# Layer-0 input product rebuilt as wide matmuls plus PE transposes, rank offset moved from the activation bias into the counts, and PE work interleaved in passes A and B

A Trainium2 kernel in raw Bass, reviewed for correctness before it was run.

## The reference

~~~python
import numpy as np
import jax
import jax.numpy as jnp
def _softmax(x, axis=-1):
    return jax.nn.softmax(x, axis=axis)
def _gelu(x):
    return jax.nn.gelu(x, approximate=True)
def _silu(x):
    return jax.nn.silu(x)
def _sigmoid(x):
    return jax.nn.sigmoid(x)
def _layernorm(x, axis=-1, eps=1e-05):
    m = jnp.mean(x, axis=axis, keepdims=True)
    v = jnp.var(x, axis=axis, keepdims=True)
    return (x - m) / jnp.sqrt(v + eps)
def _scatter_add(tgt, idx, src, axis=0):
    return tgt.at[idx].add(src)
def _segment_sum(src, seg, n):
    return jax.ops.segment_sum(src, seg, n)
kernel_name = 'mk_adj_resnorm_d2_adj_r2_c6b4b3'
def setup_inputs(seed: int=0):
    np.random.seed(seed)
    _w = jnp.asarray
    def _rec_inputs():
        import jax
        import jax.numpy as jnp
        _gk = jax.random.key(seed)
        x = 0.0001732 + 1 * jax.random.normal(jax.random.fold_in(_gk, 1), (5120, 64), jnp.float32)
        _a = jax.random.bernoulli(jax.random.fold_in(_gk, 2), 0.0015625, (5120, 5120))
        _af = _a.astype(jnp.float32)
        _af = _af * jax.random.uniform(jax.random.fold_in(_gk, 3), (5120, 5120), jnp.float32, 0.05, 0.02)
        adj = _af
        return (x, adj)
    x, adj = _rec_inputs()
    def _L0_gnn_setup():
        import jax, jax.numpy as jnp
        import numpy as np
        N_USERS = 2048
        N_ITEMS = 3072
        EMB = 64
        LN_EPS = 1e-05
        key = jax.random.key(seed)
        ks = jax.random.split(key, 10)
        N = N_USERS + N_ITEMS
        ego = jax.random.normal(ks[0], (N, EMB), jnp.float32)
        adj = (jax.random.uniform(ks[1], (N, N), jnp.float32) < 0.01).astype(jnp.float32) * 0.02
        xav = float(np.sqrt(6.0 / (EMB + EMB)))
        W_u = jax.random.uniform(ks[2], (EMB, EMB), jnp.float32, -xav, xav)
        W_i = jax.random.uniform(ks[3], (EMB, EMB), jnp.float32, -xav, xav)
        diag_u = jax.random.uniform(ks[4], (N_USERS,), jnp.float32, 0.99, 1.01)
        diag_i = jax.random.uniform(ks[5], (N_ITEMS,), jnp.float32, 0.99, 1.01)
        par_u = jax.random.uniform(ks[6], (2,), jnp.float32, 0.0, 0.99)
        par_i = jax.random.uniform(ks[7], (2,), jnp.float32, 0.0, 0.99)
        ln_gamma = jnp.ones((EMB,), jnp.float32)
        ln_beta = jnp.zeros((EMB,), jnp.float32)
        return {'ego_embeddings': ego, 'adj': adj, 'W_u': W_u, 'diag_u': diag_u, 'par_u': par_u, 'W_i': W_i, 'diag_i': diag_i, 'par_i': par_i, 'ln_gamma': ln_gamma, 'ln_beta': ln_beta}
    _L0_gnn_all = _L0_gnn_setup()
    _L0_gnn_in = {k: v for k, v in _L0_gnn_all.items() if k in ('W_u', 'diag_u', 'par_u', 'W_i', 'diag_i', 'par_i', 'ln_gamma', 'ln_beta')}
    del _L0_gnn_all
    def _L1_gnn_setup():
        import jax, jax.numpy as jnp
        import numpy as np
        N, D_IN, D_OUT = (4096, 64, 64)
        MAX_NEIGH = 100
        DECAY = 0.5
        key = jax.random.key(seed)
        k1, k2, k3, k4 = jax.random.split(key, 4)
        stdv = 1.0 / np.sqrt(D_OUT)
        inputs = {'input': jax.random.normal(k1, (N, D_IN), dtype=jnp.float32), 'adj': jax.random.randint(k2, (N, N), 0, 2).astype(jnp.float32), 'weight': jax.random.uniform(k3, (D_IN, D_OUT), minval=-stdv, maxval=stdv, dtype=jnp.float32), 'bias': jax.random.uniform(k4, (D_OUT,), minval=-stdv, maxval=stdv, dtype=jnp.float32)}
        return inputs
    _L1_gnn_all = _L1_gnn_setup()
    _L1_gnn_in = {k: v for k, v in _L1_gnn_all.items() if k in ('weight', 'bias')}
    del _L1_gnn_all
    return {'x': x, 'adj': adj, 'L0_gnn_W_u': _L0_gnn_in['W_u'], 'L0_gnn_diag_u': _L0_gnn_in['diag_u'], 'L0_gnn_par_u': _L0_gnn_in['par_u'], 'L0_gnn_W_i': _L0_gnn_in['W_i'], 'L0_gnn_diag_i': _L0_gnn_in['diag_i'], 'L0_gnn_par_i': _L0_gnn_in['par_i'], 'L0_gnn_ln_gamma': _L0_gnn_in['ln_gamma'], 'L0_gnn_ln_beta': _L0_gnn_in['ln_beta'], 'L1_gnn_weight': _L1_gnn_in['weight'], 'L1_gnn_bias': _L1_gnn_in['bias']}
def reference(x, adj, L0_gnn_W_u, L0_gnn_diag_u, L0_gnn_par_u, L0_gnn_W_i, L0_gnn_diag_i, L0_gnn_par_i, L0_gnn_ln_gamma, L0_gnn_ln_beta, L1_gnn_weight, L1_gnn_bias):
    import jax
    import jax.numpy as jnp
    def _L0_gnn_ref(ego_embeddings, adj, W_u, diag_u, par_u, W_i, diag_i, par_i, ln_gamma, ln_beta):
        import jax, jax.numpy as jnp
        import numpy as np
        N_USERS = 2048
        N_ITEMS = 3072
        EMB = 64
        LN_EPS = 1e-05
        nu = diag_u.shape[0]
        res = ego_embeddings
        ego_u = ego_embeddings[:nu]
        ego_i = ego_embeddings[nu:]
        u = par_u[0] * par_u[1] * (diag_u[:, None] * ego_u @ W_u) + ego_u
        i = par_i[0] * par_i[1] * (diag_i[:, None] * ego_i @ W_i) + ego_i
        e = jnp.concatenate([u, i], axis=0)
        h = adj @ (adj.T @ e)
        mu = jnp.mean(h, axis=-1, keepdims=True)
        var = jnp.var(h, axis=-1, keepdims=True)
        out = (h - mu) * jax.lax.rsqrt(var + LN_EPS) * ln_gamma + ln_beta + res
        return out
    def _L1_gnn_ref(input, adj, weight, bias):
        import jax, jax.numpy as jnp
        import numpy as np
        N, D_IN, D_OUT = (4096, 64, 64)
        MAX_NEIGH = 100
        DECAY = 0.5
        support = input @ weight
        mask = (adj != 0).astype(support.dtype)
        rank = jnp.cumsum(mask, axis=1)
        deg = rank[:, -1:]
        k = jnp.minimum(deg, float(MAX_NEIGH))
        pos = rank - (deg - k)
        w = mask * jnp.where(pos > 0, DECAY ** (k - pos), 0.0)
        out = w @ support + bias
        return out
    x = _layernorm(x + _L0_gnn_ref(x, adj, L0_gnn_W_u, L0_gnn_diag_u, L0_gnn_par_u, L0_gnn_W_i, L0_gnn_diag_i, L0_gnn_par_i, L0_gnn_ln_gamma, L0_gnn_ln_beta), axis=-1)
    x = _layernorm(x + _L1_gnn_ref(x, adj, L1_gnn_weight, L1_gnn_bias), axis=-1)
    return x
_drawn_inputs = setup_inputs
def setup_inputs(seed=0):
    import zlib
    import numpy as np
    out = dict(_drawn_inputs(seed))
    spreads = {'L0_gnn_ln_gamma': (1.0, 0.2), 'L0_gnn_ln_beta': (0.0, 0.1)}
    factors = {'L0_gnn_diag_u': 8.0, 'L0_gnn_W_i': 5.84, 'L0_gnn_diag_i': 8.0}
    for name, (base, spread) in spreads.items():
        noise = np.random.default_rng([zlib.crc32(name.encode()), seed]).standard_normal(out[name].shape)
        drawn = base * np.exp(spread * noise) if base else spread * noise
        out[name] = jnp.asarray(drawn.astype(out[name].dtype))
    for name, factor in factors.items():
        out[name] = (out[name] * factor).astype(out[name].dtype)
    return out
~~~

## The kernel before

This version passed the check below.

~~~python
from contextlib import ExitStack
import concourse.bass as bass
from concourse import mybir
F32 = mybir.dt.float32
BF16 = mybir.dt.bfloat16
U8 = mybir.dt.uint8
U16 = mybir.dt.uint16
ALU = mybir.AluOpType
ACT = mybir.ActivationFunctionType
AX = mybir.AxisListType.X
P = 128
N = 5120
D = 64
N_USERS = 2048
MAX_NEIGH = 100
LN_EPS = 1e-5
BLOCKS = N // P
CHUNK = 512
CHUNKS = N // CHUNK
PER_CHUNK = CHUNK // P
UNIT = 5
UNITS = BLOCKS // UNIT
WIDE = UNIT * CHUNK
RING = 4
A_TILES = BLOCKS * CHUNKS // UNIT
RESIDENT = 5
PAIRS = BLOCKS // 2
TURNED = 4
TURNS = WIDE // P // TURNED
HALF = CHUNK // 2
RANKS = 2 * UNIT
UNSCALE = float(2 ** (127 - MAX_NEIGH))
BIG = 128.0
SHIFT = MAX_NEIGH + 1 - BIG
FULL = CHUNKS - RESIDENT
CONSTS = 14
NORM_STEPS = 20
LAST_STEPS = 8
def adjacency_layers(
    nc, x_rows, x_cols, adj_rows, adj_cols, w_layer0, w_layer1, per_node, rows_rep, pars_rep, out
):
    w_spill = nc.dram_tensor("w_spill", [FULL, UNITS, P, WIDE], U8, kind="Internal").ap()
    ctx = ExitStack()
    with ctx:
        def sb(name, shape, dt):
            return ctx.enter_context(nc.sbuf_tensor(name, shape, dt))
        def sem(name):
            return ctx.enter_context(nc.semaphore(name))
        adj = sb("adj", [P, RING, WIDE], F32)
        halves = sb("halves", [P, 4, WIDE], BF16)
        w_bytes = sb("w_bytes", [P, PAIRS * BLOCKS * P], U8)
        stage = sb("stage", [P, 2, WIDE], U8)
        X = sb("X", [P, BLOCKS, D], F32)
        hi_mid = sb("hi_mid", [P, BLOCKS, 2 * D], BF16)
        low = sb("low", [P, BLOCKS, D], BF16)
        t = sb("t", [P, BLOCKS, D], F32)
        e_now = sb("e_now", [P, 2, D], F32)
        hT = sb("hT", [P, CHUNK], F32)
        norm = [sb(f"norm{i}", [P, PER_CHUNK, D], F32) for i in range(2)]
        sums = sb("sums", [P, 2, PER_CHUNK], F32)
        rstd = sb("rstd", [P, 2, PER_CHUNK], F32)
        ident = sb("ident", [P, P], F32)
        rank_w = sb("rank_w", [P, P], BF16)
        rest_w = sb("rest_w", [P, P], BF16)
        minus_ident = sb("minus_ident", [P, P], BF16)
        big_ident = sb("big_ident", [P, P], BF16)
        shift = sb("shift", [P, 1], F32)
        nodes = sb("nodes", [P, BLOCKS], F32)
        reps = sb("reps", [P, 3, D], F32)
        pars = sb("pars", [P, 4], F32)
        par_prod = sb("par_prod", [P, 2], F32)
        w1 = sb("w1", [P, D], F32)
        eps = sb("eps", [P, 1], F32)
        xT = w_bytes[0:D, 0:4 * N].bitcast(F32)
        w0 = t[0:D, 0:2, :].rearrange("p two d -> p (two d)")
        e_all = hi_mid[:, :, :].bitcast(F32)
        tT = hi_mid[:, :, :].rearrange("p b d -> p (b d)").bitcast(F32)
        psum = ctx.enter_context(nc.psum_tensor("psum", [P, 8 * CHUNK], F32))
        def bank(b, n=1):
            return psum[:, b * CHUNK:(b + n) * CHUNK]
        H_BANK, TURN_BANK = 5, 6
        def turn_bank(at):
            return 5 + (at % 3 if at < 2 * TURNS - 1 else 1)
        gamma, beta, bias = (reps[:, i, :].unsqueeze(1).to_broadcast([P, PER_CHUNK, D]) for i in range(3))
        inputs_in = sem("inputs_in")
        adj_in = [sem(f"adj_in{s}") for s in range(RING)]
        consts_made = sem("consts_made")
        xw_made = sem("xw_made")
        pars_made = sem("pars_made")
        e_step = sem("e_step")
        e_staged = sem("e_staged")
        tiles_used = sem("tiles_used")
        tT_copied = sem("tT_copied")
        t_turned = sem("t_turned")
        t_made = sem("t_made")
        row_masks = sem("row_masks")
        row_counts = sem("row_counts")
        rows_turned = sem("rows_turned")
        row_bytes = sem("row_bytes")
        masks_made = sem("masks_made")
        ranks_made = sem("ranks_made")
        ranks_out = sem("ranks_out")
        spilled = [sem(f"spilled{i}") for i in range(2)]
        hT_copied = sem("hT_copied")
        h_turned = sem("h_turned")
        norm_step = sem("norm_step")
        std_made = sem("std_made")
        bytes_in = [sem(f"bytes_in{s}") for s in range(RING)]
        w_by_dve = sem("w_by_dve")
        w_by_act = sem("w_by_act")
        w_used = sem("w_used")
        yT_copied = sem("yT_copied")
        o_made = sem("o_made")
        last_step = sem("last_step")
        last_std = sem("last_std")
        stored = sem("stored")
        block = ctx.enter_context(nc.Block())
        def chunk_rows(j):
            return X[:, bass.ds(j * PER_CHUNK, PER_CHUNK), :]
        def unit_at(k):
            return (k + UNITS // 2) % UNITS
        bytes_v = w_bytes[:, :].rearrange("p (q b c) -> p b q c", q=PAIRS, b=BLOCKS)
        def resident_bytes(jc):
            return lambda k: bytes_v[:, unit_at(k) * UNIT:(unit_at(k) + 1) * UNIT, PER_CHUNK * jc:PER_CHUNK * (jc + 1), :]
        def loaded_bytes(i):
            return lambda k: adj[:, 2 * i + k // 4, :].bitcast(U8)[:, k % 4 * WIDE:(k % 4 + 1) * WIDE].rearrange(
                "p (b q c) -> p b q c", b=UNIT, q=PER_CHUNK)
        def weights(k):
            return halves[:, k % 4, :].bitcast(U16).rearrange("p (b q c) -> p b q c", b=UNIT, q=PER_CHUNK)
        def loaded_wait(pair, i):
            def waits(eng, k):
                if k % 4 < 2:
                    eng.wait_ge(bytes_in[2 * i + k // 4], 16 * (pair + 1))
            return waits
        @block.sync
        def _(sp):
            for dst, src in ((xT, x_cols), (w0[:, :], w_layer0), (X[:, :, :], x_rows), (nodes[:, :], per_node),
                             (reps[:, :, :], rows_rep), (pars[:, :], pars_rep), (w1[:, :], w_layer1)):
                sp.dma_start(dst, src).then_inc(inputs_in, 16)
            TILE = P * WIDE
            rows_flat = adj_rows.rearrange("n p c -> (n p c)")
            cols_flat = adj_cols.rearrange("j g p c -> (j g p c)")
            def load_tile(source, at, s):
                sp.dma_start(adj[:, s, :], source[bass.ds(at, TILE)].rearrange("(p c) -> p c", p=P))\
                    .then_inc(adj_in[s], 16)
            for s in range(RING):
                load_tile(rows_flat, s * TILE, s)
            with sp.Fori(1, A_TILES // RING) as turn:
                at = [sp.snap(turn * (RING * TILE) + s * TILE) for s in range(RING)]
                free = [sp.snap(RING * turn + (s - RING + 1)) for s in range(RING)]
                masked = [sp.snap(2 * turn + (s - 1)) for s in range(2)]
                for s in range(RING):
                    sp.wait_ge(tiles_used, free[s])
                    if s < 2:
                        sp.wait_ge(row_masks, masked[s])
                    load_tile(rows_flat, at[s], s)
            sp.wait_ge(row_masks, 2 * PAIRS)
            for g in range(RING):
                sp.wait_ge(tiles_used, A_TILES + g - RING + 1)
                load_tile(cols_flat, g * TILE, g)
            with sp.Fori(1, CHUNKS * UNITS // RING) as turn:
                at = [sp.snap(turn * (RING * TILE) + s * TILE) for s in range(RING)]
                free = [sp.snap(RING * turn + (A_TILES + s - RING + 1)) for s in range(RING)]
                for s in range(RING):
                    sp.wait_ge(tiles_used, free[s])
                    load_tile(cols_flat, at[s], s)
            sp.wait_ge(tiles_used, A_TILES + CHUNKS * UNITS)
            for i in range(2):
                sp.wait_ge(spilled[i], 16 * (CHUNKS - RESIDENT) * UNITS // 2)
            for n in range(2 * (CHUNKS - RESIDENT)):
                s, g = n % RING, 4 - n % 2 * 4
                if n >= RING:
                    converted = (RESIDENT * UNITS + (n - RING + 1) * 4) // 2
                    sp.wait_ge(w_by_dve, converted)
                    sp.wait_ge(w_by_act, converted)
                sp.dma_start(adj[:, s, :].bitcast(U8).rearrange("p (g c) -> p g c", g=4),
                             w_spill[n // 2, g:g + 4, :, :].rearrange("g p c -> p g c")).then_inc(bytes_in[s], 16)
            parts = ((0, CHUNKS - 2), (CHUNKS - 2, CHUNKS))
            for a, b in parts:
                sp.wait_ge(last_step, LAST_STEPS * b)
                rows = slice(a * PER_CHUNK, b * PER_CHUNK)
                sp.dma_start(out[:, rows, :], X[:, rows, :]).then_inc(stored, 16)
            sp.wait_ge(stored, 16 * len(parts))
        @block.gpsimd
        def _(pool):
            for value, tile in ((0.0, ident), (-1.0, rank_w), (0.0, rest_w), (0.0, minus_ident), (0.0, big_ident),
                                (LN_EPS, eps), (SHIFT, shift)):
                nc.gpsimd.memset(tile[:, :], value).then_inc(consts_made, 1)
            pool.wait_ge(consts_made, 7)
            def select(tile, compare, fill):
                nc.gpsimd.affine_select(out=tile[:, :], in_=tile[:, :], compare_op=compare, fill=fill, base=0,
                                        pattern=[[1, P]], channel_multiplier=-1).then_inc(consts_made, 1)
            select(ident, ALU.not_equal, 1.0)
            select(minus_ident, ALU.not_equal, -1.0)
            select(big_ident, ALU.not_equal, BIG)
            select(rank_w, ALU.is_gt, 0.0)
            select(rest_w, ALU.is_ge, -1.0)
            pool.wait_ge(consts_made, 12)
            select(rank_w, ALU.not_equal, BIG - 1.0)
            select(rest_w, ALU.not_equal, -BIG)
            pool.wait_ge(e_step, 12)
            for i in range(2):
                nc.gpsimd.tensor_copy(e_now[:, i, :], e_all[:, PAIRS * i, :]).then_inc(e_staged, 1)
            with pool.Fori(1, PAIRS) as pair:
                for i in range(2):
                    pool.wait_ge(tiles_used, 4 * pair + 2 * i - 2)
                    nc.gpsimd.tensor_copy(
                        e_now[:, i, :].unsqueeze(1), e_all[:, bass.ds(pair + PAIRS * i, 1), :]
                    ).then_inc(e_staged, 1)
        @block.tensor
        def _(pe):
            pe.wait_ge(inputs_in, 16 * 7)
            pe.wait_ge(consts_made, CONSTS)
            for k in range(BLOCKS // 8):
                for i in range(8):
                    b = 8 * k + i
                    w = w0[:, D:2 * D] if b < (N - N_USERS) // P else w0[:, 0:D]
                    last = nc.tensor.matmul(bank(k)[:, i * D:(i + 1) * D], xT[:, b * P:(b + 1) * P], w,
                                            start=True, stop=True)
                last.then_inc(xw_made, 1)
            def tile_times_e(pair, s, first, final):
                i, half = s // 2, s % 2
                if half == 0:
                    pe.wait_ge(e_staged, 2 * pair + i + 1)
                pe.wait_ge(adj_in[s], 16 * (pair + 1))
                for k in range(UNIT):
                    c = half * UNIT + k
                    low_row = c % 2 * D
                    last = nc.tensor.matmul(
                        bank(c // 2)[low_row:low_row + D, :], e_now[:, i, :], adj[:, s, k * CHUNK:(k + 1) * CHUNK],
                        start=first and i == 0, stop=final and i == 1, skip_group_check=True)
                last.then_inc(tiles_used, 1)
            def turn_rows(pair, half, first):
                pe.wait_ge(row_counts, 2 * pair + half + 1)
                for n in range(TURNS):
                    at = half * TURNS + n
                    if not (first and at < 2):
                        pe.wait_ge(row_bytes, 2 * TURNS * pair + at - 1)
                    for b in range(TURNED):
                        cols = slice((TURNED * n + b) * P, (TURNED * n + b + 1) * P)
                        to = bank(turn_bank(at))[:, b * P:(b + 1) * P]
                        nc.tensor.matmul(to, halves[:, 2 + half, cols], minus_ident[:, :], start=True, stop=False)
                        last = nc.tensor.matmul(to, halves[:, half, cols], big_ident[:, :], start=False, stop=True)
                    last.then_inc(rows_turned, 1)
            def pair_a(pair, first, final):
                tile_times_e(pair, 0, first, final)
                if not first:
                    turn_rows(pair - 1, 1, False)
                tile_times_e(pair, 1, first, final)
                tile_times_e(pair, 2, first, final)
                turn_rows(pair, 0, first)
                tile_times_e(pair, 3, first, final)
            pair_a(0, True, False)
            with pe.Fori(1, PAIRS - 1) as pair:
                pair_a(pair, False, False)
            pair_a(PAIRS - 1, False, True)
            turn_rows(PAIRS - 1, 1, False)
            for k in range(CHUNKS // 2):
                pe.wait_ge(tT_copied, k + 1)
                if k == 0:
                    pe.wait_ge(row_bytes, 2 * TURNS * PAIRS)
                if k >= 3:
                    pe.wait_ge(t_made, 2 * (k - 2))
                for q in range(PER_CHUNK):
                    last = nc.tensor.transpose(bank(5 + k % 3)[:, q * P:(q + 1) * P],
                                               tT[:, k * CHUNK + q * P:k * CHUNK + (q + 1) * P], ident[:, :])
                last.then_inc(t_turned, 1)
            pe.wait_ge(t_made, CHUNKS)
            def turn_h(s, first):
                pe.wait_ge(hT_copied, s + 1)
                if not first:
                    pe.wait_ge(norm_step, (s - 1) * NORM_STEPS + 1)
                for q in range(PER_CHUNK):
                    last = nc.tensor.transpose(bank(TURN_BANK)[:, q * P:(q + 1) * P], hT[:, q * P:(q + 1) * P],
                                               ident[:, :])
                last.then_inc(h_turned, 1)
            def chunk_b(s, ranks, first=False, second=False):
                for g in range(UNITS):
                    pe.wait_ge(adj_in[g % RING], 16 * (A_TILES // RING) + 16 * (2 * s + g // RING + 1))
                    if ranks:
                        pe.wait_ge(masks_made, s * UNITS + g + 1)
                    if g == 0 and not first:
                        pe.wait_ge(hT_copied, s)
                    for b in range(UNIT):
                        for half in range(2 if ranks else 0):
                            n = 2 * (UNIT * g + b) + half
                            if not (first and n < 2):
                                pe.wait_ge(ranks_out, s * RANKS * UNITS + n - 1)
                            to = bank(half)[:, 0:HALF]
                            if n >= 2:
                                g_, b_ = (g, b - 1) if b else (g - 1, UNIT - 1)
                                at = b_ * CHUNK + half * HALF
                                nc.tensor.matmul(to, rest_w[:, :], halves[:, g_ % RING, at:at + HALF],
                                                 start=False, stop=False, skip_group_check=True)
                            at = b * CHUNK + half * HALF
                            nc.tensor.matmul(to, rank_w[:, :], halves[:, g % RING, at:at + HALF], start=n < 2,
                                             stop=True, skip_group_check=True).then_inc(ranks_made, 1)
                        row = (UNIT * g + b) % 2 * D
                        last = nc.tensor.matmul(
                            bank(H_BANK)[row:row + D, :], t[:, UNIT * g + b, :],
                            adj[:, g % RING, b * CHUNK:(b + 1) * CHUNK],
                            start=g == 0 and b < 2, stop=g == UNITS - 1 and b >= UNIT - 2)
                    last.then_inc(tiles_used, 1)
                    if g == 1 and not first:
                        turn_h(s - 1, second)
            chunk_b(0, True, first=True)
            chunk_b(1, True, second=True)
            with pe.Fori(2, FULL) as s:
                chunk_b(s, True)
            with pe.Fori(FULL, CHUNKS) as s:
                chunk_b(s, False)
            turn_h(CHUNKS - 1, False)
            def turn_y(jc, first):
                pe.wait_ge(yT_copied, jc + 1)
                if not first:
                    pe.wait_ge(last_step, LAST_STEPS * (jc - 1) + 1)
                for q in range(PER_CHUNK):
                    last = nc.tensor.matmul(bank(TURN_BANK)[:, q * D:(q + 1) * D], hT[:, q * P:(q + 1) * P], w1[:, :],
                                            start=True, stop=True)
                last.then_inc(o_made, 1)
            def chunk_c(jc, parity, place):
                for k in range(UNITS):
                    g = unit_at(k)
                    if k == 0 and place >= 2:
                        pe.wait_ge(yT_copied, jc - 1)
                    ready = w_by_act if k % 2 else w_by_dve
                    pe.wait_ge(ready, jc * (UNITS // 2) + k // 2 + 1)
                    if k == UNITS - 1:
                        pe.wait_ge(norm_step, CHUNKS * NORM_STEPS)
                    out_bank = bank(parity)
                    for b in range(UNIT):
                        nc.tensor.matmul(out_bank, hi_mid[:, UNIT * g + b, :],
                                         halves[:, k % 4, b * CHUNK:(b + 1) * CHUNK],
                                         start=k == 0 and b == 0, stop=False, skip_group_check=True)
                    for b in range(UNIT):
                        row = (UNIT * k + b) % 2 * D
                        last = nc.tensor.matmul(out_bank[row:row + D, :], low[:, UNIT * g + b, :],
                                                halves[:, k % 4, b * CHUNK:(b + 1) * CHUNK],
                                                start=False, stop=k == UNITS - 1 and b >= UNIT - 2,
                                                skip_group_check=True)
                    last.then_inc(w_used, 1)
                    if k == 1 and place >= 1:
                        turn_y(jc - 1, place == 1)
            pe.wait_ge(norm_step, (CHUNKS - 1) * NORM_STEPS)
            pe.wait_ge(ranks_out, FULL * RANKS * UNITS)
            for jc in range(RESIDENT + 1):
                chunk_c(jc, jc % 2, jc)
            with pe.Fori(0, (CHUNKS - RESIDENT - 1) // 2) as pair:
                for i in range(2):
                    chunk_c(2 * pair + (RESIDENT + 1 + i), i, RESIDENT)
            turn_y(CHUNKS - 1, False)
        @block.scalar
        def _(act):
            nc.scalar.preload_act_table_set("sqrt_and_others")
            def write_row_bytes(pair, half):
                for n in range(TURNS):
                    at = half * TURNS + n
                    act.wait_ge(rows_turned, 2 * TURNS * pair + at + 1)
                    nc.scalar.activation(w_bytes[:, bass.ds(pair * (BLOCKS * P) + at * CHUNK, CHUNK)],
                                         bank(turn_bank(at)), ACT.Relu, bias=shift[:, :]).then_inc(row_bytes, 1)
            act.wait_ge(consts_made, CONSTS)
            write_row_bytes(0, 0)
            with act.Fori(1, PAIRS) as pair:
                write_row_bytes(pair - 1, 1)
                write_row_bytes(pair, 0)
            act.wait_ge(tiles_used, A_TILES)
            for k in range(CHUNKS // 2):
                nc.scalar.activation(tT[:, k * CHUNK:(k + 1) * CHUNK], bank(k), ACT.Copy).then_inc(tT_copied, 1)
            write_row_bytes(PAIRS - 1, 1)
            def std(n, steps, of_step, made):
                act.wait_ge(of_step, steps)
                nc.scalar.activation(rstd[:, n, :], sums[:, n, :], ACT.Sqrt, bias=eps[:, :], scale=1.0 / D)\
                    .then_inc(made, 1)
            def chunk_b(s, ranks, first=False):
                for g in range(UNITS):
                    if ranks:
                        if not (first and g < 2):
                            act.wait_ge(spilled[g % 2], 16 * (s * (UNITS // 2) + g // 2))
                        for n in range(RANKS):
                            at = s * RANKS * UNITS + g * RANKS + n
                            act.wait_ge(ranks_made, at + 1)
                            nc.scalar.activation(stage[:, g % 2, n * HALF:(n + 1) * HALF], bank(n % 2)[:, 0:HALF],
                                                 ACT.Relu, bias=shift[:, :]).then_inc(ranks_out, 1)
                        act.wait_ge(ranks_out, s * RANKS * UNITS + (g + 1) * RANKS)
                        act.dma_start(w_spill[bass.ds(s, 1), g, :, :].rearrange("a p c -> p (a c)"),
                                      stage[:, g % 2, :]).then_inc(spilled[g % 2], 16)
                    if not first and g == 2:
                        std(0, (s - 1) * NORM_STEPS + 5, norm_step, std_made)
                    if not first and g == 4:
                        std(1, (s - 1) * NORM_STEPS + 14, norm_step, std_made)
                act.wait_ge(tiles_used, A_TILES + (s + 1) * UNITS)
                if not first:
                    act.wait_ge(h_turned, s)
                nc.scalar.activation(hT[:, :], bank(H_BANK), ACT.Copy).then_inc(hT_copied, 1)
            chunk_b(0, True, first=True)
            with act.Fori(1, FULL) as s:
                chunk_b(s, True)
            with act.Fori(FULL, CHUNKS) as s:
                chunk_b(s, False)
            def copy_y(jc, parity, first):
                act.wait_ge(w_used, (jc + 1) * UNITS)
                if first:
                    act.wait_ge(h_turned, CHUNKS)
                else:
                    act.wait_ge(o_made, jc)
                nc.scalar.activation(hT[:, :], bank(parity), ACT.Copy).then_inc(yT_copied, 1)
            def convert(jc, parity, place, waits, source):
                for k in range(1, UNITS, 2):
                    waits(act, k)
                    if place == 0 and k < 4:
                        std(k // 2, (CHUNKS - 1) * NORM_STEPS + (5, 14)[k // 2], norm_step, std_made)
                        act.wait_ge(ranks_made, FULL * RANKS * UNITS)
                    else:
                        act.wait_ge(w_used, jc * UNITS + k - 3)
                    nc.scalar.activation(weights(k), source(k), ACT.Copy, scale=128.0)\
                        .then_inc(w_by_act, 1)
                    if k == 1 and place >= 1:
                        copy_y(jc - 1, 1 - parity, place == 1)
                    if k == 5 and place >= 1:
                        std(0, LAST_STEPS * (jc - 1) + 6, last_step, last_std)
            act.wait_ge(row_bytes, 2 * TURNS * PAIRS)
            for jc in range(RESIDENT):
                convert(jc, jc % 2, jc, lambda eng, k: None, resident_bytes(jc))
            convert(RESIDENT, RESIDENT % 2, RESIDENT, loaded_wait(0, 0), loaded_bytes(0))
            with act.Fori(0, (CHUNKS - RESIDENT - 1) // 2) as pair:
                for i in range(2):
                    convert(2 * pair + (RESIDENT + 1 + i), i, RESIDENT, loaded_wait(pair + i, 1 - i), loaded_bytes(1 - i))
            copy_y(CHUNKS - 1, 1, False)
            std(0, LAST_STEPS * (CHUNKS - 1) + 6, last_step, last_std)
        @block.vector
        def _(dve):
            dve.wait_ge(inputs_in, 16 * 7)
            v4 = pars[:, :].rearrange("p (k two) -> p k two", two=2)
            nc.vector.tensor_tensor(par_prod[:, :], v4[:, :, 0], v4[:, :, 1], ALU.mult).then_inc(pars_made, 1)
            dve.wait_ge(pars_made, 1)
            items = (N - N_USERS) // P
            nc.vector.tensor_scalar(nodes[:, 0:items], nodes[:, 0:items], par_prod[:, 1:2], None, ALU.mult)\
                .then_inc(e_step, 1)
            nc.vector.tensor_scalar(nodes[:, items:BLOCKS], nodes[:, items:BLOCKS], par_prod[:, 0:1], None, ALU.mult)\
                .then_inc(e_step, 1)
            dve.wait_ge(e_step, 2)
            for k in range(BLOCKS // 8):
                dve.wait_ge(xw_made, k + 1)
                group = slice(8 * k, 8 * k + 8)
                nc.vector.tensor_tensor(
                    e_all[:, group, :], bank(k).rearrange("p (b d) -> p b d", d=D),
                    nodes[:, group].unsqueeze(2).to_broadcast([P, 8, D]), ALU.mult).then_inc(e_step, 1)
                dve.wait_ge(e_step, 2 * k + 3)
                nc.vector.tensor_tensor(e_all[:, group, :], e_all[:, group, :], X[:, group, :], ALU.add)\
                    .then_inc(e_step, 1)
            def count_rows(pair, first):
                for half in range(2):
                    pe_done = 2 * TURNS * pair + (half - 1) * TURNS
                    dve.wait_ge(adj_in[half], 16 * (pair + 1))
                    if not first:
                        dve.wait_ge(rows_turned, pe_done)
                    nc.vector.tensor_scalar(halves[:, half, :], adj[:, half, :], 0.0, None, ALU.not_equal)\
                        .then_inc(row_masks, 1)
                    dve.wait_ge(row_masks, 2 * pair + half + 1)
                    if half:
                        dve.wait_ge(row_counts, 2 * pair + 1)
                    before = halves[:, 2, WIDE - 1:WIDE] if half else 0.0
                    nc.vector.tensor_tensor_scan(halves[:, 2 + half, :], halves[:, half, :], halves[:, half, :],
                                                 before, ALU.add, ALU.max).then_inc(row_counts, 1)
            count_rows(0, True)
            with dve.Fori(1, PAIRS) as pair:
                count_rows(pair, False)
            t_v = t[:, :, :].rearrange("p (c q) d -> p c q d", q=PER_CHUNK)
            for k in range(CHUNKS // 2):
                dve.wait_ge(t_turned, k + 1)
                turned = bank(5 + k % 3).rearrange("p (q h d) -> p q h d", q=PER_CHUNK, h=2)
                nc.vector.tensor_copy(t_v[:, 2 * k, :, :], turned[:, :, 0, :]).then_inc(t_made, 1)
                nc.vector.tensor_copy(t_v[:, 2 * k + 1, :, :], turned[:, :, 1, :]).then_inc(t_made, 1)
            a, b_ = (n[:, :, :] for n in norm)
            def wide(v):
                return v.unsqueeze(2).to_broadcast([P, PER_CHUNK, D])
            def norm_part(s, chunk, part):
                base = s * NORM_STEPS
                done = [0, 5, 14, 20][part]
                def step(ins):
                    nonlocal done
                    ins.then_inc(norm_step, 1)
                    done += 1
                    dve.wait_ge(norm_step, base + done)
                if part == 0:
                    dve.wait_ge(h_turned, s + 1)
                    turned = bank(TURN_BANK).rearrange("p (q h d) -> p q h d", q=PER_CHUNK, h=2)
                    step(nc.vector.tensor_reduce(a, turned.rearrange("p q h d -> p q d h"), AX, ALU.add))
                    step(nc.vector.tensor_reduce(sums[:, 0, :], a, AX, ALU.add))
                    step(nc.vector.scalar_tensor_tensor(b_, wide(sums[:, 0, :]), -1.0 / D, a, ALU.mult, ALU.add))
                    step(nc.vector.tensor_tensor(a, b_, b_, ALU.mult))
                    step(nc.vector.tensor_reduce(sums[:, 0, :], a, AX, ALU.add))
                elif part == 1:
                    dve.wait_ge(std_made, 2 * s + 1)
                    step(nc.vector.reciprocal(rstd[:, 0, :], rstd[:, 0, :]))
                    step(nc.vector.tensor_tensor(a, b_, wide(rstd[:, 0, :]), ALU.mult))
                    step(nc.vector.tensor_tensor(a, a, gamma, ALU.mult))
                    step(nc.vector.tensor_tensor(a, a, beta, ALU.add))
                    step(nc.vector.scalar_tensor_tensor(a, chunk_rows(chunk), 2.0, a, ALU.mult, ALU.add))
                    step(nc.vector.tensor_reduce(sums[:, 1, :], a, AX, ALU.add))
                    step(nc.vector.scalar_tensor_tensor(b_, wide(sums[:, 1, :]), -1.0 / D, a, ALU.mult, ALU.add))
                    step(nc.vector.tensor_tensor(a, b_, b_, ALU.mult))
                    step(nc.vector.tensor_reduce(sums[:, 1, :], a, AX, ALU.add))
                else:
                    dve.wait_ge(std_made, 2 * s + 2)
                    blocks = bass.ds(chunk * PER_CHUNK, PER_CHUNK)
                    step(nc.vector.reciprocal(rstd[:, 1, :], rstd[:, 1, :]))
                    step(nc.vector.tensor_tensor(chunk_rows(chunk), b_, wide(rstd[:, 1, :]), ALU.mult))
                    step(nc.vector.tensor_scalar(hi_mid[:, blocks, 0:D], chunk_rows(chunk), UNSCALE, None, ALU.mult))
                    step(nc.vector.scalar_tensor_tensor(a, chunk_rows(chunk), UNSCALE, hi_mid[:, blocks, 0:D],
                                                        ALU.mult, ALU.subtract))
                    step(nc.vector.tensor_copy(hi_mid[:, blocks, D:2 * D], a))
                    step(nc.vector.tensor_tensor(low[:, blocks, :], a, hi_mid[:, blocks, D:2 * D], ALU.subtract))
            def chunk_b(s, ranks, chunk_before, first=False):
                for g in range(UNITS):
                    if ranks:
                        dve.wait_ge(adj_in[g % RING], 16 * (A_TILES // RING) + 16 * (2 * s + g // RING + 1))
                        if not (first and g < RING):
                            dve.wait_ge(ranks_made, (s * UNITS + g - RING + 1) * RANKS + 2)
                        nc.vector.tensor_scalar(halves[:, g % RING, :], adj[:, g % RING, :], 0.0, None,
                                                ALU.not_equal).then_inc(masks_made, 1)
                    if not first and g in (1, 3, 5):
                        norm_part(s - 1, chunk_before, g // 2)
            dve.wait_ge(rows_turned, 2 * TURNS * PAIRS)
            chunk_b(0, True, None, first=True)
            with dve.Fori(1, FULL) as s:
                chunk_b(s, True, s + (RESIDENT - 1))
            chunk_b(FULL, False, CHUNKS - 1)
            with dve.Fori(FULL + 1, CHUNKS) as s:
                chunk_b(s, False, s - (FULL + 1))
            def last_norm(jc, part):
                done = [0, 6][part]
                def step(ins):
                    nonlocal done
                    ins.then_inc(last_step, 1)
                    done += 1
                    dve.wait_ge(last_step, LAST_STEPS * jc + done)
                if part == 0:
                    dve.wait_ge(o_made, jc + 1)
                    step(nc.vector.tensor_tensor(a, bank(TURN_BANK)[:, 0:PER_CHUNK * D].rearrange(
                        "p (q d) -> p q d", d=D), bias, ALU.add))
                    step(nc.vector.tensor_tensor(a, a, chunk_rows(jc), ALU.add))
                    step(nc.vector.tensor_reduce(sums[:, 0, :], a, AX, ALU.add))
                    step(nc.vector.scalar_tensor_tensor(b_, wide(sums[:, 0, :]), -1.0 / D, a, ALU.mult, ALU.add))
                    step(nc.vector.tensor_tensor(a, b_, b_, ALU.mult))
                    step(nc.vector.tensor_reduce(sums[:, 0, :], a, AX, ALU.add))
                else:
                    dve.wait_ge(last_std, jc + 1)
                    step(nc.vector.reciprocal(rstd[:, 0, :], rstd[:, 0, :]))
                    step(nc.vector.tensor_tensor(chunk_rows(jc), b_, wide(rstd[:, 0, :]), ALU.mult))
            def convert(jc, place, waits, source):
                for k in range(0, UNITS, 2):
                    waits(dve, k)
                    if place == 0 and k < 4:
                        norm_part(CHUNKS - 1, RESIDENT - 1, k // 2)
                        dve.wait_ge(ranks_made, FULL * RANKS * UNITS)
                        dve.wait_ge(row_bytes, 2 * TURNS * PAIRS)
                    else:
                        dve.wait_ge(w_used, jc * UNITS + k - 3)
                    nc.vector.tensor_scalar(weights(k), source(k), 128.0, None, ALU.mult)\
                        .then_inc(w_by_dve, 1)
                    if place == 0 and k == 2:
                        norm_part(CHUNKS - 1, RESIDENT - 1, 2)
                    if place >= 1 and k == 4:
                        last_norm(jc - 1, 0)
                    if place >= 1 and k == 6:
                        last_norm(jc - 1, 1)
            for jc in range(RESIDENT):
                convert(jc, jc, lambda eng, k: None, resident_bytes(jc))
            convert(RESIDENT, RESIDENT, loaded_wait(0, 0), loaded_bytes(0))
            with dve.Fori(0, (CHUNKS - RESIDENT - 1) // 2) as pair:
                for i in range(2):
                    convert(2 * pair + (RESIDENT + 1 + i), RESIDENT, loaded_wait(pair + i, 1 - i), loaded_bytes(1 - i))
            last_norm(CHUNKS - 1, 0)
            last_norm(CHUNKS - 1, 1)
_INS = ["x_rows", "x_cols", "adj_rows", "adj_cols", "w_layer0", "w_layer1", "per_node", "rows_rep", "pars_rep"]
def kernel(x, adj, L0_gnn_W_u, L0_gnn_diag_u, L0_gnn_par_u, L0_gnn_W_i, L0_gnn_diag_i, L0_gnn_par_i,
           L0_gnn_ln_gamma, L0_gnn_ln_beta, L1_gnn_weight, L1_gnn_bias):
    import numpy as np
    import concourse.bacc as bacc
    from concourse.bass_utils import run_bass_kernel_spmd
    x, adj = np.asarray(x), np.asarray(adj)
    weight = np.asarray(L1_gnn_weight)
    x, adj = x[::-1], adj[::-1, ::-1]
    rows = np.stack([np.asarray(v) for v in (L0_gnn_ln_gamma, L0_gnn_ln_beta, L1_gnn_bias)])
    pars = np.concatenate([np.asarray(L0_gnn_par_u), np.asarray(L0_gnn_par_i)])
    by_rows = adj.reshape(2, PAIRS, P, 2, WIDE).transpose(1, 0, 3, 2, 4).reshape(A_TILES, P, WIDE)
    cols = adj.reshape(CHUNKS, CHUNK, UNITS, UNIT, P)
    cols = np.concatenate([cols[RESIDENT:], cols[:RESIDENT]])
    arrays = {
        "x_rows": x.reshape(BLOCKS, P, D).transpose(1, 0, 2),
        "x_cols": x.T,
        "adj_rows": by_rows,
        "adj_cols": cols.transpose(0, 2, 4, 3, 1).reshape(CHUNKS, UNITS, P, WIDE),
        "w_layer0": np.concatenate([np.asarray(L0_gnn_W_u), np.asarray(L0_gnn_W_i)], axis=1),
        "w_layer1": np.concatenate([weight, weight], axis=0),
        "per_node": np.concatenate([np.asarray(L0_gnn_diag_u), np.asarray(L0_gnn_diag_i)])[::-1].reshape(BLOCKS, P).T,
        "rows_rep": np.broadcast_to(rows, (P, 3, D)),
        "pars_rep": np.broadcast_to(pars, (P, 4)),
    }
    arrays = {name: np.ascontiguousarray(a) for name, a in arrays.items()}
    nc = bacc.Bacc("TRN2", target_bir_lowering=False, num_devices=1)
    args = [nc.dram_tensor(n, arrays[n].shape, F32, kind="ExternalInput").ap() for n in _INS]
    out = nc.dram_tensor("out_rows", (P, BLOCKS, D), F32, kind="ExternalOutput").ap()
    adjacency_layers(nc, *args, out)
    result = run_bass_kernel_spmd(nc, [arrays], core_ids=[0]).results[0]["out_rows"]
    return np.ascontiguousarray(result.reshape(P, BLOCKS, D).transpose(1, 0, 2).reshape(N, D)[::-1])
~~~

## The change

The change cuts TensorE and ScalarE time. The layer-0 product `x @ W` now runs as ten 512-column matmuls in transposed form. ScalarE copies these out, and PE transposes bring them back to node rows.
The constant 27 of the rank bytes moves out of the Relu bias: the row scan starts from it, and a `minus_ident` × `shift` matmul seeds the rank banks, so both Relu evacuations need no bias operand.
In pass A the row turns are spread between the adjacency matmuls. In the rank chunks of pass B each unit's five blocks are split into left and right column halves, so that neighbouring products use opposite column halves of the array and both get equal work.

~~~diff
--- before.py
+++ after.py
@@ -30,10 +30,15 @@
 HALF = CHUNK // 2
 RANKS = 2 * UNIT
 UNSCALE = float(2 ** (127 - MAX_NEIGH))
 BIG = 128.0
-SHIFT = MAX_NEIGH + 1 - BIG
+SHIFT = BIG - MAX_NEIGH - 1
 FULL = CHUNKS - RESIDENT
+LEFT, RIGHT, BOTH = (0, HALF), (HALF, CHUNK), (0, CHUNK)
+B_PRODUCTS = (((0, 0, LEFT), (1, 1, LEFT)), ((0, 0, RIGHT), (1, 1, RIGHT)), ((2, 0, LEFT), (3, 1, LEFT)),
+              ((2, 0, RIGHT), (3, 1, RIGHT)), ((4, 0, LEFT), (4, 1, RIGHT)))
+B_WIDE_PRODUCTS = ((0, 0, BOTH), (1, 1, BOTH), (2, 0, BOTH), (3, 1, BOTH), (4, 0, LEFT), (4, 1, RIGHT))
+E_STEPS0 = 2
 CONSTS = 14
 NORM_STEPS = 20
 LAST_STEPS = 8
 def adjacency_layers(
@@ -63,17 +68,18 @@
         rank_w = sb("rank_w", [P, P], BF16)
         rest_w = sb("rest_w", [P, P], BF16)
         minus_ident = sb("minus_ident", [P, P], BF16)
         big_ident = sb("big_ident", [P, P], BF16)
-        shift = sb("shift", [P, 1], F32)
+        shift = sb("shift", [P, 1], BF16)
         nodes = sb("nodes", [P, BLOCKS], F32)
         reps = sb("reps", [P, 3, D], F32)
         pars = sb("pars", [P, 4], F32)
         par_prod = sb("par_prod", [P, 2], F32)
         w1 = sb("w1", [P, D], F32)
         eps = sb("eps", [P, 1], F32)
         xT = w_bytes[0:D, 0:4 * N].bitcast(F32)
         w0 = t[0:D, 0:2, :].rearrange("p two d -> p (two d)")
+        xwT = halves[:, 0:2, :].rearrange("p s c -> p (s c)").bitcast(F32)
         e_all = hi_mid[:, :, :].bitcast(F32)
         tT = hi_mid[:, :, :].rearrange("p b d -> p (b d)").bitcast(F32)
         psum = ctx.enter_context(nc.psum_tensor("psum", [P, 8 * CHUNK], F32))
         def bank(b, n=1):
@@ -85,8 +91,10 @@
         inputs_in = sem("inputs_in")
         adj_in = [sem(f"adj_in{s}") for s in range(RING)]
         consts_made = sem("consts_made")
         xw_made = sem("xw_made")
+        xwT_copied = sem("xwT_copied")
+        xw_turned = sem("xw_turned")
         pars_made = sem("pars_made")
         e_step = sem("e_step")
         e_staged = sem("e_staged")
         tiles_used = sem("tiles_used")
@@ -197,9 +205,9 @@
             select(rest_w, ALU.is_ge, -1.0)
             pool.wait_ge(consts_made, 12)
             select(rank_w, ALU.not_equal, BIG - 1.0)
             select(rest_w, ALU.not_equal, -BIG)
-            pool.wait_ge(e_step, 12)
+            pool.wait_ge(e_step, E_STEPS0 + 3 * (CHUNKS // 2))
             for i in range(2):
                 nc.gpsimd.tensor_copy(e_now[:, i, :], e_all[:, PAIRS * i, :]).then_inc(e_staged, 1)
             with pool.Fori(1, PAIRS) as pair:
                 for i in range(2):
@@ -210,16 +218,21 @@
         @block.tensor
         def _(pe):
             pe.wait_ge(inputs_in, 16 * 7)
             pe.wait_ge(consts_made, CONSTS)
-            for k in range(BLOCKS // 8):
-                for i in range(8):
-                    b = 8 * k + i
-                    w = w0[:, D:2 * D] if b < (N - N_USERS) // P else w0[:, 0:D]
-                    last = nc.tensor.matmul(bank(k)[:, i * D:(i + 1) * D], xT[:, b * P:(b + 1) * P], w,
-                                            start=True, stop=True)
-                last.then_inc(xw_made, 1)
-            def tile_times_e(pair, s, first, final):
+            for c in range(CHUNKS):
+                w = w0[:, D:2 * D] if c < (N - N_USERS) // CHUNK else w0[:, 0:D]
+                nc.tensor.matmul(bank(c // 2)[c % 2 * D:c % 2 * D + D, :], w, xT[:, c * CHUNK:(c + 1) * CHUNK],
+                                 start=True, stop=True).then_inc(xw_made, 1)
+            for k in range(CHUNKS // 2):
+                pe.wait_ge(xwT_copied, k + 1)
+                if k >= 3:
+                    pe.wait_ge(e_step, E_STEPS0 + 3 * (k - 3) + 2)
+                for q in range(PER_CHUNK):
+                    at = k * CHUNK + q * P
+                    last = nc.tensor.transpose(bank(5 + k % 3)[:, q * P:(q + 1) * P], xwT[:, at:at + P], ident[:, :])
+                last.then_inc(xw_turned, 1)
+            def tile_times_e(pair, s, first, final, turns=()):
                 i, half = s // 2, s % 2
                 if half == 0:
                     pe.wait_ge(e_staged, 2 * pair + i + 1)
                 pe.wait_ge(adj_in[s], 16 * (pair + 1))
@@ -228,34 +241,37 @@
                     low_row = c % 2 * D
                     last = nc.tensor.matmul(
                         bank(c // 2)[low_row:low_row + D, :], e_now[:, i, :], adj[:, s, k * CHUNK:(k + 1) * CHUNK],
                         start=first and i == 0, stop=final and i == 1, skip_group_check=True)
-                last.then_inc(tiles_used, 1)
-            def turn_rows(pair, half, first):
-                pe.wait_ge(row_counts, 2 * pair + half + 1)
-                for n in range(TURNS):
-                    at = half * TURNS + n
-                    if not (first and at < 2):
-                        pe.wait_ge(row_bytes, 2 * TURNS * pair + at - 1)
-                    for b in range(TURNED):
-                        cols = slice((TURNED * n + b) * P, (TURNED * n + b + 1) * P)
-                        to = bank(turn_bank(at))[:, b * P:(b + 1) * P]
-                        nc.tensor.matmul(to, halves[:, 2 + half, cols], minus_ident[:, :], start=True, stop=False)
-                        last = nc.tensor.matmul(to, halves[:, half, cols], big_ident[:, :], start=False, stop=True)
-                    last.then_inc(rows_turned, 1)
+                    if k == UNIT - 1:
+                        last.then_inc(tiles_used, 1)
+                    if c % 2 and turns:
+                        turn_rows(*turns.pop(0))
+            def turn_rows(pair, at, first=False):
+                half, n = at // TURNS, at % TURNS
+                if n == 0:
+                    pe.wait_ge(row_counts, 2 * pair + half + 1)
+                if not (first and at < 2):
+                    pe.wait_ge(row_bytes, 2 * TURNS * pair + at - 1)
+                for b in range(TURNED):
+                    cols = slice((TURNED * n + b) * P, (TURNED * n + b + 1) * P)
+                    to = bank(turn_bank(at))[:, b * P:(b + 1) * P]
+                    nc.tensor.matmul(to, halves[:, 2 + half, cols], minus_ident[:, :], start=True, stop=False)
+                    last = nc.tensor.matmul(to, halves[:, half, cols], big_ident[:, :], start=False, stop=True)
+                last.then_inc(rows_turned, 1)
             def pair_a(pair, first, final):
-                tile_times_e(pair, 0, first, final)
-                if not first:
-                    turn_rows(pair - 1, 1, False)
-                tile_times_e(pair, 1, first, final)
-                tile_times_e(pair, 2, first, final)
-                turn_rows(pair, 0, first)
-                tile_times_e(pair, 3, first, final)
+                before = [] if first else [(pair - 1, TURNS + n) for n in range(TURNS)]
+                tile_times_e(pair, 0, first, final, before)
+                tile_times_e(pair, 1, first, final, before)
+                turns = [(pair, n, first) for n in range(TURNS)]
+                tile_times_e(pair, 2, first, final, turns)
+                tile_times_e(pair, 3, first, final, turns)
             pair_a(0, True, False)
             with pe.Fori(1, PAIRS - 1) as pair:
                 pair_a(pair, False, False)
             pair_a(PAIRS - 1, False, True)
-            turn_rows(PAIRS - 1, 1, False)
+            for n in range(TURNS):
+                turn_rows(PAIRS - 1, TURNS + n)
             for k in range(CHUNKS // 2):
                 pe.wait_ge(tT_copied, k + 1)
                 if k == 0:
                     pe.wait_ge(row_bytes, 2 * TURNS * PAIRS)
@@ -273,34 +289,42 @@
                 for q in range(PER_CHUNK):
                     last = nc.tensor.transpose(bank(TURN_BANK)[:, q * P:(q + 1) * P], hT[:, q * P:(q + 1) * P],
                                                ident[:, :])
                 last.then_inc(h_turned, 1)
+            def adj_times_t(g, products):
+                for b, upper, (c0, c1) in products:
+                    last = nc.tensor.matmul(
+                        bank(H_BANK)[upper * D:(upper + 1) * D, c0:c1], t[:, UNIT * g + b, :],
+                        adj[:, g % RING, b * CHUNK + c0:b * CHUNK + c1],
+                        start=g == 0 and b < 2, stop=g == UNITS - 1 and b >= 2, skip_group_check=True)
+                return last
             def chunk_b(s, ranks, first=False, second=False):
                 for g in range(UNITS):
                     pe.wait_ge(adj_in[g % RING], 16 * (A_TILES // RING) + 16 * (2 * s + g // RING + 1))
                     if ranks:
                         pe.wait_ge(masks_made, s * UNITS + g + 1)
                     if g == 0 and not first:
                         pe.wait_ge(hT_copied, s)
-                    for b in range(UNIT):
-                        for half in range(2 if ranks else 0):
+                    for b in range(UNIT if ranks else 0):
+                        for half in range(2):
                             n = 2 * (UNIT * g + b) + half
                             if not (first and n < 2):
                                 pe.wait_ge(ranks_out, s * RANKS * UNITS + n - 1)
                             to = bank(half)[:, 0:HALF]
-                            if n >= 2:
+                            if n < 2:
+                                nc.tensor.matmul(to, minus_ident[:, :], shift[:, :].to_broadcast([P, HALF]),
+                                                 start=True, stop=False, skip_group_check=True)
+                            else:
                                 g_, b_ = (g, b - 1) if b else (g - 1, UNIT - 1)
                                 at = b_ * CHUNK + half * HALF
                                 nc.tensor.matmul(to, rest_w[:, :], halves[:, g_ % RING, at:at + HALF],
                                                  start=False, stop=False, skip_group_check=True)
                             at = b * CHUNK + half * HALF
-                            nc.tensor.matmul(to, rank_w[:, :], halves[:, g % RING, at:at + HALF], start=n < 2,
+                            nc.tensor.matmul(to, rank_w[:, :], halves[:, g % RING, at:at + HALF], start=False,
                                              stop=True, skip_group_check=True).then_inc(ranks_made, 1)
-                        row = (UNIT * g + b) % 2 * D
-                        last = nc.tensor.matmul(
-                            bank(H_BANK)[row:row + D, :], t[:, UNIT * g + b, :],
-                            adj[:, g % RING, b * CHUNK:(b + 1) * CHUNK],
-                            start=g == 0 and b < 2, stop=g == UNITS - 1 and b >= UNIT - 2)
+                        last = adj_times_t(g, B_PRODUCTS[b])
+                    if not ranks:
+                        last = adj_times_t(g, B_WIDE_PRODUCTS)
                     last.then_inc(tiles_used, 1)
                     if g == 1 and not first:
                         turn_h(s - 1, second)
             chunk_b(0, True, first=True)
@@ -351,15 +375,17 @@
             turn_y(CHUNKS - 1, False)
         @block.scalar
         def _(act):
             nc.scalar.preload_act_table_set("sqrt_and_others")
+            for k in range(CHUNKS // 2):
+                act.wait_ge(xw_made, 2 * k + 2)
+                nc.scalar.activation(xwT[:, k * CHUNK:(k + 1) * CHUNK], bank(k), ACT.Copy).then_inc(xwT_copied, 1)
             def write_row_bytes(pair, half):
                 for n in range(TURNS):
                     at = half * TURNS + n
                     act.wait_ge(rows_turned, 2 * TURNS * pair + at + 1)
                     nc.scalar.activation(w_bytes[:, bass.ds(pair * (BLOCKS * P) + at * CHUNK, CHUNK)],
-                                         bank(turn_bank(at)), ACT.Relu, bias=shift[:, :]).then_inc(row_bytes, 1)
-            act.wait_ge(consts_made, CONSTS)
+                                         bank(turn_bank(at)), ACT.Relu).then_inc(row_bytes, 1)
             write_row_bytes(0, 0)
             with act.Fori(1, PAIRS) as pair:
                 write_row_bytes(pair - 1, 1)
                 write_row_bytes(pair, 0)
@@ -379,9 +405,9 @@
                         for n in range(RANKS):
                             at = s * RANKS * UNITS + g * RANKS + n
                             act.wait_ge(ranks_made, at + 1)
                             nc.scalar.activation(stage[:, g % 2, n * HALF:(n + 1) * HALF], bank(n % 2)[:, 0:HALF],
-                                                 ACT.Relu, bias=shift[:, :]).then_inc(ranks_out, 1)
+                                                 ACT.Relu).then_inc(ranks_out, 1)
                         act.wait_ge(ranks_out, s * RANKS * UNITS + (g + 1) * RANKS)
                         act.dma_start(w_spill[bass.ds(s, 1), g, :, :].rearrange("a p c -> p (a c)"),
                                       stage[:, g % 2, :]).then_inc(spilled[g % 2], 16)
                     if not first and g == 2:
@@ -437,17 +463,19 @@
             nc.vector.tensor_scalar(nodes[:, 0:items], nodes[:, 0:items], par_prod[:, 1:2], None, ALU.mult)\
                 .then_inc(e_step, 1)
             nc.vector.tensor_scalar(nodes[:, items:BLOCKS], nodes[:, items:BLOCKS], par_prod[:, 0:1], None, ALU.mult)\
                 .then_inc(e_step, 1)
-            dve.wait_ge(e_step, 2)
-            for k in range(BLOCKS // 8):
-                dve.wait_ge(xw_made, k + 1)
-                group = slice(8 * k, 8 * k + 8)
-                nc.vector.tensor_tensor(
-                    e_all[:, group, :], bank(k).rearrange("p (b d) -> p b d", d=D),
-                    nodes[:, group].unsqueeze(2).to_broadcast([P, 8, D]), ALU.mult).then_inc(e_step, 1)
-                dve.wait_ge(e_step, 2 * k + 3)
-                nc.vector.tensor_tensor(e_all[:, group, :], e_all[:, group, :], X[:, group, :], ALU.add)\
+            dve.wait_ge(e_step, E_STEPS0)
+            for k in range(CHUNKS // 2):
+                dve.wait_ge(xw_turned, k + 1)
+                for half in range(2):
+                    blocks = slice((2 * k + half) * PER_CHUNK, (2 * k + half + 1) * PER_CHUNK)
+                    turned = bank(5 + k % 3).rearrange("p (q h d) -> p q h d", q=PER_CHUNK, h=2)[:, :, half, :]
+                    nc.vector.tensor_tensor(e_all[:, blocks, :], turned, nodes[:, blocks].unsqueeze(2).to_broadcast(
+                        [P, PER_CHUNK, D]), ALU.mult).then_inc(e_step, 1)
+                dve.wait_ge(e_step, E_STEPS0 + 3 * k + 2)
+                blocks = slice(2 * k * PER_CHUNK, (2 * k + 2) * PER_CHUNK)
+                nc.vector.tensor_tensor(e_all[:, blocks, :], e_all[:, blocks, :], X[:, blocks, :], ALU.add)\
                     .then_inc(e_step, 1)
             def count_rows(pair, first):
                 for half in range(2):
                     pe_done = 2 * TURNS * pair + (half - 1) * TURNS
@@ -458,9 +486,9 @@
                         .then_inc(row_masks, 1)
                     dve.wait_ge(row_masks, 2 * pair + half + 1)
                     if half:
                         dve.wait_ge(row_counts, 2 * pair + 1)
-                    before = halves[:, 2, WIDE - 1:WIDE] if half else 0.0
+                    before = halves[:, 2, WIDE - 1:WIDE] if half else SHIFT
                     nc.vector.tensor_tensor_scan(halves[:, 2 + half, :], halves[:, half, :], halves[:, half, :],
                                                  before, ALU.add, ALU.max).then_inc(row_counts, 1)
             count_rows(0, True)
             with dve.Fori(1, PAIRS) as pair:
~~~

## The check

The check is the build for the chip, then a run in the instruction-level simulator with its race detector on. The run must end, and the outputs must be finite and agree with the reference within bounds. The ways it can end:

A. it passes
B. a data race: two accesses to the same memory (SBUF, PSUM or DRAM) that nothing orders, a PSUM bank conflict among them
C. a semaphore race: a wait that different increments can meet, or an increment or clear that is not ordered with a wait and can change what the wait sees
D. deadlock or hang: instructions wait on each other for ever, whether the build finds the cycle, the simulator stops, or the run times out
E. NaN or inf turns up in an output or on the way
F. wrong values: finite, but they differ from the reference by more than the check allows
G. a read of memory that was never written or still holds another tile's data, or an access out of bounds
H. the build refuses the kernel: no space, an operand or instruction that the hardware rules do not allow, or a check of the builder such as low-precision accumulation
I. the chip stops the program with an error

## The review, before the run

**Least trusted: `adj_times_t` in the rank chunks.**
The flag is `start=g == 0 and b < 2`, and `B_PRODUCTS` now visits blocks 0 and 1 twice each, once for LEFT and once for RIGHT. With g = 0 the order into `bank(H_BANK)` is:
- (0, lower, LEFT) with start, then (1, upper, LEFT) with start.
- (0, lower, RIGHT) with start, then (1, upper, RIGHT) with start.
- (2, lower, LEFT) and (3, upper, LEFT) without start.

The Trainium skill's PSUM page says a starting matmul clears the written bits of the whole 2 KiB bank on the quadrants it writes, not only the columns it writes. Columns 0:256 and 256:512 share that bank.

The start on (0, lower, RIGHT) therefore clears the bits of lower LEFT, which holds block 0's product. (2, lower, LEFT) then finds clear bits and overwrites it. In the upper half, (1, upper, RIGHT) clears block 1's LEFT sum and (3, upper, LEFT) overwrites it.

The old code had one start per row half over all 512 columns, so nothing was lost. `B_WIDE_PRODUCTS` is also safe: its only starts are (0, 0, BOTH) and (1, 1, BOTH), in disjoint quadrants.

The new `skip_group_check=True` removes the group check that might have objected.

**Size of the loss.** `FULL` = 5 chunks run with ranks. In each, 256 of 512 nodes lose source blocks 0 and 1, which is 256 of 5120 sources. With about 8 neighbours per row, that is 0.4 expected lost terms, so about a third of those 1280 nodes get a wrong `h`. Layernorm keeps such errors at order one, and layer 1 spreads them. All values stay finite.

**Checked and found safe**
- Input product: `(N - N_USERS) // CHUNK` = 6, so chunks 0–5 take `W_i`. Banks 0–4 each hold two chunks on opposite partitions, and ACT waits `xw_made` ≥ 2k+2.
- `xwT` is 2560 fp32, exactly `halves[:, 0:2, :]`. DVE overwrites those slots only after `xw_turned` reaches 5, when every transpose has read them.
- Banks 5–7: the transpose for k ≥ 3 waits `e_step` ≥ 2+3(k−3)+2, after both multiplies that read the bank. The first `turn_rows` waits `row_counts`, which DVE raises after all of those.
- Banks 0–4: `tile_times_e` follows `xwT_copied` ≥ 5.
- `e_step` ends at 2+15 = 17, which is what Pool waits for.
- Layout `(q h d)` with `half` gives block 4(2k+half)+q, matching `nodes` and `X`.
- Pass A turns: odd c gives two turns in the first tile and three in the second, so five per half. `rows_turned`, `row_bytes` and the 5/6/7 bank rotation keep their old order. DVE's waits 10p−5 and 10p are met by turns already issued, so there is no cycle.
- `tiles_used` is attached to the last matmul of each tile, before the trailing turn.
- Offset, rows: the scan starts at 27 and the second half inherits it, so a hit gives 128−(count+27) = 101−count, as before. Misses are negative and Relu gives 0. The counts stay exact in bf16.
- Offset, columns: the seed is −27 in banks 0 and 1, and `rank_w` follows with `start=False` on the same columns. `ranks_out` guards reuse.
- ACT's dropped `consts_made` wait: `eps` is still ordered through PE's wait and `xw_made`.
- bf16 `shift` with a zero-step broadcast as moving operand is unusual but breaks no stated rule.
- Products: without the flag problem, LEFT gets 0, 2, 4 + 1, 3 and RIGHT gets 0, 2 + 1, 3, 4, so coverage is complete.

**Chances:** A 10%, B 2%, C 1%, D 2%, E 1%, F 80%, G 1%, H 3%, I 0%.

Forecast: F

## The result

The version gave wrong values.

~~~text
output 0 (5120, 64): relative error 2.999e-02 (under 2e-2 is asked for); farthest at (915, 61): -0.8648696541786194 for -1.9576857089996338
~~~

## The repair

A later version passed the same check. Against the failing version:

~~~diff
--- before.py
+++ after.py
@@ -295,7 +295,7 @@
                     last = nc.tensor.matmul(
                         bank(H_BANK)[upper * D:(upper + 1) * D, c0:c1], t[:, UNIT * g + b, :],
                         adj[:, g % RING, b * CHUNK + c0:b * CHUNK + c1],
-                        start=g == 0 and b < 2, stop=g == UNITS - 1 and b >= 2, skip_group_check=True)
+                        start=g == 0 and b < 2 and c0 == 0, stop=g == UNITS - 1 and b >= 2, skip_group_check=True)
                 return last
             def chunk_b(s, ranks, first=False, second=False):
                 for g in range(UNITS):
~~~

## Why

**The fault.** `adj_times_t` sets `start=g == 0 and b < 2`. In the rank chunks, `B_PRODUCTS` visits blocks 0 and 1 twice each, once for columns 0:256 (`LEFT`) and once for columns 256:512 (`RIGHT`). That makes four starting matmuls per chunk, all into `bank(H_BANK)`, where the old code had two.

A bank holds 512 fp32, so both column halves share one. The Trainium skill's page on PSUM says that a starting matmul clears the written bits of the whole bank on the 32-partition quadrants it writes, and leaves the data in place. A later matmul without start overwrites where the bit is clear.

With g = 0, the order on partitions 0–63 is:
1. (0, 0, LEFT), start: block 0's product is written to columns 0:256 and their bits are set.
2. (0, 0, RIGHT), start: the bits of all 512 columns are cleared, and only 256:512 are set again.
3. (2, 0, LEFT), no start: columns 0:256 have clear bits, so block 2 replaces block 0's sum.
4. (2, 0, RIGHT), no start: bits are set, so it adds correctly.

Partitions 64–127 go the same way: (1, 1, RIGHT) clears block 1's `LEFT` bits and (3, 1, LEFT) overwrites. So in chunks s = 0 to 4 (`FULL` = 5), every left-half node loses source blocks 0 and 1 from `adj @ t`. Everything stays finite.

**The message.** Output row 915 is kernel node 5119 − 915 = 4204, because the host reverses the rows. That is chunk 8 (4096 to 4607), column 108, which lies in `LEFT`. `cols` is rotated by `RESIDENT` = 5, so chunk 8 is s = 3, a rank chunk. The farthest element therefore sits where the fault can write wrong sums.

By the draw's density a row has about 8 neighbours, and 256 of 5120 sources are dropped, so 0.4 terms are expected to be lost per row. About a third of the 1280 affected rows lose something, some 420 of 5120. Errors that start in a minority of the rows fit an element that misses by 1.09 alongside an overall error of only 2.999e-02. This is an estimate. The error formula is not shown.

**The repair.** The one changed line adds `and c0 == 0` to `start`. Now, in a rank chunk, only (0, 0, LEFT) and (1, 1, LEFT) start, one in each partition half. The first `RIGHT` product finds its bits cleared by the `LEFT` start and overwrites what the bank held before. Nothing clears the bits again within the chunk, so all later products add.

In `B_WIDE_PRODUCTS`, the `BOTH` entries have `c0` = 0 and keep their start, so the wide chunks behave as before. This cures the arithmetic and does not merely silence the check.

The rest of the change is untouched in the passing version: the wide input product and its transposes, the rank offset in the scan and in the seed matmul, the bias-free Relus, the interleaved row turns and the new `stop` condition. None of it caused the failure. `skip_group_check=True` also stays.

**Not settled.** No run shows how many elements were wrong, or whether the group check would have refused the failing flags without `skip_group_check=True`.

## On a chip

Yes, a chip would give the same kind of wrong sums: the Trainium skill's PSUM page reports, as measured on trn2, that a second start in the same bank and quadrant makes the first group's next matmul overwrite its partial sum, with no error raised. No run on a chip is shown.

## The review in hindsight

The review was right on both letter and cause. The deciding step was writing out the g = 0 order of `B_PRODUCTS` with its start flags and setting it against a clear that covers the whole bank, not only the written columns: "The start on (0, lower, RIGHT) therefore clears the bits of lower LEFT, which holds block 0's product." It also separated `B_WIDE_PRODUCTS`, whose starts lie in disjoint quadrants, and the repair leaves that path's flags unchanged.

Its count of lost terms (0.4 per affected row, about a third of 1280 nodes) follows from the draw's density, but no run confirms it. It stopped at "order one" for a wrong row and did not carry this through to an error over the whole output. The reported figure was only about 1.5 times the limit, so the step from a real fault to a failed check had less room than the review suggests.

The rest of its safe list held up, since the repair touches nothing there.

## What to carry to other kernels

When a matmul output is split into column pieces that share a PSUM bank, recount the start flags per bank and quadrant. While a piece there still has products to add, no other piece may start. In the repaired rank chunks the first matmul issued in each partition half starts and covers all of that half's quadrants; the other piece's first matmul then finds clear bits and overwrites by itself, and its columns are disjoint. Write out the issue order of the first few products, because a start on one piece wipes the accumulation state of its neighbour without touching the data or, on a chip, raising an error. On sparse data such a loss may reach only some rows, so the total error can sit close to the limit.
